# A change to a kernel

A Trainium2 kernel in raw Bass. Each change is traced through the code before it is run; then its result is given, and at the end why.

## The inputs

From the reference program:

~~~python
kernel_name = 'mk_vit_tower_d2_tok_img768_r4_dcd939'
~~~

The reference program's inputs, by name, type and shape:

~~~text
x: float32 [8, 3, 128, 128]
L0_tok_W: float32 [192, 768]
L0_tok_b: float32 [192]
L0_attn_w_inp: float32 [1, 192, 576]
L0_attn_b_inp: float32 [576]
L0_attn_w_out: float32 [1, 192, 192]
L0_attn_b_out: float32 [192]
L0_attn_omega: float32 [16, 16]
L0_ffn_Wg: float32 [192, 4]
L0_ffn_bg: float32 [4]
L0_ffn_Wge: float32 [4, 192, 8]
L0_ffn_bge: float32 [4, 8]
L0_ffn_W1: float32 [32, 192, 768]
L0_ffn_b1: float32 [32, 768]
L0_ffn_W2: float32 [32, 768, 192]
L0_ffn_b2: float32 [32, 192]
L1_attn_Wq: float32 [192, 192]
L1_attn_bq: float32 [192]
L1_attn_Wk: float32 [192, 192]
L1_attn_bk: float32 [192]
L1_attn_Wv: float32 [192, 192]
L1_attn_bv: float32 [192]
L1_attn_Wo: float32 [192, 192]
L1_attn_bo: float32 [192]
L1_ffn_gate_weight: float32 [8, 192]
L1_ffn_gate_bias: float32 [8]
L1_ffn_w1: float32 [8, 128, 192]
L1_ffn_w2: float32 [8, 192, 128]
L1_ffn_w3: float32 [8, 128, 192]
L1_ffn_sw1: float32 [128, 192]
L1_ffn_sw2: float32 [192, 128]
L1_ffn_sw3: float32 [128, 192]
~~~

## The kernel

This version passes the check below. Parts that the changes do not touch are left out, as marked.

~~~python
from contextlib import ExitStack, nullcontext
import numpy as np
import concourse.bass as bass
from concourse import mybir
F32 = mybir.dt.float32
I32 = mybir.dt.int32
U32 = mybir.dt.uint32
ALU = mybir.AluOpType
ACT = mybir.ActivationFunctionType
X = mybir.AxisListType.X
P = 128
NIMG, NCH, IMG, PATCH = 8, 3, 128, 16
SIDE = IMG // PATCH
SEQ = SIDE * SIDE
TOK = NIMG * SEQ
NT = TOK // P
IPT = P // SEQ
D = 192
DA, DB = P, D - P
PD = NCH * PATCH * PATCH
KP = PD // P
H, HD = 12, 16
HPAD = 32
HG = P // HPAD
HB = H // HG
NPAIR = H // 2
VW = HD + 1
LN_EPS = 1e-5
RFM_EPS = 1e-6
G, EG = 4, 8
NE = G * EG
HID = 768
KH = HID // P
PICKS = 4
NOV = (TOK * PICKS) // P - 1
SLOTS = (NE + NOV) * P
XW = D + DB
XR = XW + 1
RING = 4
ROUNDS = NE // RING
OV_ROUNDS = -(-NOV // RING)
OVPAD = (OV_ROUNDS + 1) * RING
E1, INTER = 8, 128
N1 = E1 + 1
BIG = 1.0e30
BANK = 512
CONST = {}
# ... lines 48 to 53 left out
NCONST = _at
def shape_constants():
    c = np.zeros((P, NCONST), np.float32)
    def put(name, a):
        c[:, CONST[name][0]:CONST[name][1]] = a
# ... lines 59 to 80 left out
def vit_tower(nc, dram, consts, out, dbg=None):
    es = ExitStack()
    with es:
        def sb(name, shape, dt=F32):
            return es.enter_context(nc.sbuf_tensor(name, shape, dt))
        def sem(name):
            return es.enter_context(nc.semaphore(name))
        x_slots = nc.dram_tensor("x_slots", ((NE + OVPAD) * P, XR), F32).ap()
        y_picks = nc.dram_tensor("y_picks", (PICKS * TOK + P, D), F32).ap()
        cst = sb("cst", [P, NCONST])
        def const(name, rows=P, cols=None):
            a, b = CONST[name]
            return cst[0:rows, a:(b if cols is None else a + cols)]
# ... lines 94 to 110 left out
        xnT = sb("xnT", [P, 2, TOK])
        wqkv0 = sb("wqkv0", [P, 2, 3 * D])
        bqk0 = sb("bqk0", [P, 3])
        bv = [sb(f"bv{a}", [P, D // 2]) for a in range(2)]
        wo = [sb(f"wo{a}", [P, 2, D]) for a in range(2)]
        bo = [sb(f"bo{a}", [P, D]) for a in range(2)]
        omega8 = sb("omega8", [HD, P // HD, HD])
        omega_bd = sb("omega_bd", [P, P])
        wqkv1 = sb("wqkv1", [P, 2, 3 * D])
# ... lines 120 to 135 left out
        attT = sb("attT", [P, NT, 2, P])
        wroute = sb("wroute", [P, 2, G + NE])
# ... lines 138 to 179 left out
        gate_rows, gate_wT, gate_b = empty_row[0:E1, 0:XW], sb("gate_wT", [P, 2, E1]), sb("gate_b", [P, E1])
        score, biased = sb("score", [P, NT, E1]), sb("biased", [P, NT, E1])
# ... lines 182 to 187 left out
        ps = es.enter_context(nc.psum_tensor("ps", [P, 8, BANK], F32))
        x_in_dma = [sem(f"x_in_dma{c}") for c in range(NCH)]
        wtok_dma, ident_dma, const_dma, attn0_dma, attn1_dma = sem("wtok_dma"), sem("ident_dma"), sem("const_dma"), sem("attn0_dma"), sem("attn1_dma")
        pads_zeroed = sem("pads_zeroed")
        x_by_col_ready = [sem(f"x_by_col_ready{c}") for c in range(NCH)]
        wtokT_mm, wtokT_sb = sem("wtokT_mm"), sem("wtokT_sb")
        patches_mm, patches_act, patches_dve = sem("patches_mm"), sem("patches_act"), sem("patches_dve")
# ... lines 195 to 197 left out
        xn_ready, xnT_mm, xnT_sb = sem("xn_ready"), sem("xnT_mm"), sem("xnT_sb")
        omega_mm, omega_sb = sem("omega_mm"), sem("omega_sb")
        qkT0_mm, qkT0_sb = sem("qkT0_mm"), sem("qkT0_sb")
        v_mm, v_sb = sem("v_mm"), sem("v_sb")
        qk_mm, feat_centred, feat_exp, qk_pad_ready = sem("qk_mm"), sem("feat_centred"), sem("feat_exp"), sem("qk_pad_ready")
        rope_sum = sem("rope_sum")
        qk_padT_mm, qk_padT_sb = sem("qk_padT_mm"), sem("qk_padT_sb")
# ... lines 205 to 207 left out
        route_dma, empty_dma, empty_ready = sem("route_dma"), sem("empty_dma"), sem("empty_ready")
# ... lines 209 to 222 left out
        gate_mm, score_ready = sem("gate_mm"), sem("score_ready")
# ... lines 224 to 226 left out
        ident = const("ident")
        def number_of_ov_tiles(engine):
            engine.wait_ge(tile_info_ready, TILE_INFO)
            return engine.value_load(ov_tiles[0:1, 0:1], min_val=0, max_val=NOV)
        def where_tile(engine, tiles, ov_round, step):
            if ov_round is None or (isinstance(ov_round, int) and ov_round * RING + step < 0):
                return nullcontext()
            return engine.If(tiles > ov_round * RING + step)
        def rounds(engine, tiles, body):
            body(0, None, True)
            with engine.Fori(1, ROUNDS - 1) as i:
                body(i, None, False)
            body(ROUNDS - 1, -1, False)
            with engine.Fori(0, OV_ROUNDS) as r:
                with engine.If(tiles > r * RING):
                    body(r + ROUNDS, r, False)
                engine.nop()
        NATTN = 8
        def load_columns(q, dst, src, done):
            q.dma_start(dst[:, 0, :], src[0:DA, :]).then_inc(done, 16)
            q.dma_start(dst[0:DB, 1, :], src[DA:D, :]).then_inc(done, 16)
        def load_bv(q, dst, src, done):
            s = src.rearrange("(j p d) -> p j d", p=2, d=HD)
            for par in range(2):
                q.dma_start(dst[par * SEQ:(par + 1) * SEQ, :].rearrange("p (j d) -> p j d", d=HD),
                            s[par:par + 1].to_broadcast([SEQ, NPAIR, HD])).then_inc(done, 16)
        def load_row(q, dst, src, done):
            q.dma_start(dst[:, :], src.unsqueeze(0).to_broadcast([P, src.shape[0]])).then_inc(done, 16)
        def patch_job(copy, n):
            c, part = n // 2, n % 2
            dst = patchesT[:, 2 * c:2 * c + 2, :].rearrange("p k (s w) -> p k s w", w=SIDE)[:, :, :, part * 4:part * 4 + 4]
            src = ps[:, PATCH_BANK[n], :].rearrange("p (w k s) -> p k s w", w=4, k=2)
            return copy(dst, src)
        def regroup_channel(copy, c):
            return copy(x_by_col[:, c].rearrange("p w (r q) -> p w r q", q=PATCH),
                        x_in[:, c, :].rearrange("p (r w q) -> p w r q", w=SIDE, q=PATCH))
        block = es.enter_context(nc.Block())
        @block.sync
        def _(sp):
            xv = dram["x"].rearrange("b c (hp hh r) w -> c hh b hp (r w)", hp=SIDE, hh=2)
            for c in range(NCH):
                for hh in range(2):
                    sp.dma_start(x_in[hh * SEQ:(hh + 1) * SEQ, c, :], xv[c, hh]).then_inc(x_in_dma[c], 16)
            sp.dma_start(cst[:, P:NCONST], consts[:, P:NCONST]).then_inc(const_dma, 16)
            load_row(sp, btok[:, :], dram["L0_tok_b"], attn0_dma)
            load_columns(sp, wqkv0, dram["L0_attn_w_inp"][0], attn0_dma)
            sp.dma_start(bqk0[:, :], dram["L0_attn_b_inp"][0:2 * D].rearrange("(c p) -> p c", p=P), allow_slow_non_contiguous=True).then_inc(attn0_dma, 16)
            load_bv(sp, bv[0], dram["L0_attn_b_inp"][2 * D:3 * D], attn0_dma)
            sp.dma_start(omega8[:, :, :], dram["L0_attn_omega"].unsqueeze(1).to_broadcast([HD, P // HD, HD])).then_inc(attn0_dma, 16)
            load_columns(sp, wo[0], dram["L0_attn_w_out"][0], attn0_dma)
            load_row(sp, bo[0], dram["L0_attn_b_out"], attn0_dma)
            w1v = wqkv1[:, :, :]
            for n, name in enumerate(("L1_attn_Wq", "L1_attn_Wk", "L1_attn_Wv")):
                load_columns(sp, w1v[:, :, n * D:(n + 1) * D], dram[name], attn1_dma)
            load_row(sp, bqk1[:, 0:D], dram["L1_attn_bq"], attn1_dma)
            load_row(sp, bqk1[:, D:2 * D], dram["L1_attn_bk"], attn1_dma)
            load_bv(sp, bv[1], dram["L1_attn_bv"], attn1_dma)
            load_columns(sp, wo[1], dram["L1_attn_Wo"], attn1_dma)
            load_row(sp, bo[1], dram["L1_attn_bo"], attn1_dma)
            pw = dram["L0_ffn_Wge"].rearrange("g d e -> d g e")
            for c, (a, b) in enumerate(((0, DA), (DA, D))):
                sp.dma_start(wroute[0:b - a, c, 0:G], dram["L0_ffn_Wg"][a:b, :]).then_inc(route_dma, 16)
                sp.dma_start(wroute[0:b - a, c, G:G + NE].rearrange("p (g e) -> p g e", g=G), pw[a:b]).then_inc(route_dma, 16)
            sp.dma_start(broute[:, 0:G], dram["L0_ffn_bg"].unsqueeze(0).to_broadcast([P, G])).then_inc(route_dma, 16)
            sp.dma_start(broute[:, G:G + NE], dram["L0_ffn_bge"].rearrange("g e -> (g e)").unsqueeze(0).to_broadcast([P, NE])).then_inc(route_dma, 16)
            sp.dma_start(b1_rows[:, :], dram["L0_ffn_b1"]).then_inc(route_dma, 16)
            sp.dma_start(b2_rows[:, :], dram["L0_ffn_b2"]).then_inc(route_dma, 16)
            sp.wait_ge(empty_ready, 2)
            sp.dma_start(x_slots[0:SLOTS, :].rearrange("(r p) c -> p r c", p=P), empty_row[:, :].unsqueeze(1).to_broadcast([P, SLOTS // P, XR])).then_inc(empty_dma, 16)
            def load_expert(e, u, done):
                one = bass.ds(e, 1)
                w1d = dram["L0_ffn_W1"][one, :, :].rearrange("a d m -> (a d) m")
                sp.dma_start(w1[:, u, :], w1d[0:DA, :]).then_inc(done, 16)
                sp.dma_start(w1_tail[0:DB, u, :], w1d[DA:D, 0:HID // 2]).then_inc(done, 16)
                sp.dma_start(w1_tail[DB:P, u, :], w1d[DA:D, HID // 2:HID]).then_inc(done, 16)
                sp.dma_start(w2[:, u], dram["L0_ffn_W2"][one, :, :].rearrange("a (c p) d -> p (a c) d", p=P)).then_inc(done, 16)
            def load_rows(tile, u, done):
                sp.dma_start(x_rows[:, u, :], x_slots[bass.ds(tile * P, P), :]).then_inc(done, 16)
            for u in range(RING):
                load_expert(u, u, w_dma[u])
            sp.wait_ge(embed_mm, NT)
            for m, (name, shared) in enumerate((("L1_ffn_w1", "L1_ffn_sw1"), ("L1_ffn_w3", "L1_ffn_sw3"))):
                tail = slice(m * DB, (m + 1) * DB)
                sp.dma_start(w13_raw[:, 0, m, :], dram[shared][:, 0:DA]).then_inc(ffn_dma, 16)
                sp.dma_start(w13_raw_tail[:, 0, tail], dram[shared][:, DA:D]).then_inc(ffn_dma, 16)
                w = dram[name].rearrange("e i d -> i e d")
                sp.dma_start(w13_raw[:, 1:N1, m, :], w[:, :, 0:DA]).then_inc(ffn_dma, 16)
                sp.dma_start(w13_raw_tail[:, 1:N1, tail], w[:, :, DA:D]).then_inc(ffn_dma, 16)
            sp.dma_start(w2_raw[:, 0, :], dram["L1_ffn_sw2"][0:DA, :]).then_inc(ffn_dma, 16)
            sp.dma_start(w2_raw_tail[:, 0, :], dram["L1_ffn_sw2"][DA:D, :]).then_inc(ffn_dma, 16)
            w = dram["L1_ffn_w2"].rearrange("e d i -> d e i")
            sp.dma_start(w2_raw[:, 1:N1, :], w[0:DA]).then_inc(ffn_dma, 16)
            sp.dma_start(w2_raw_tail[:, 1:N1, :], w[DA:D]).then_inc(ffn_dma, 16)
            sp.wait_ge(empty_dma, 16)
            sp.dma_start(gate_rows[:, 0:D], dram["L1_ffn_gate_weight"]).then_inc(ffn_dma, 16)
            sp.dma_start(gate_rows[:, D:XW], dram["L1_ffn_gate_weight"][:, DA:D]).then_inc(ffn_dma, 16)
            load_row(sp, gate_b, dram["L1_ffn_gate_bias"], ffn_dma)
            sp.wait_ge(scatter_dma, 16 * PICKS * NT)
# ... lines 325 to 410 left out
        def _(act):
# ... lines 412 to 414 left out
            def turned_tokens(r):
                act.wait_ge(moments, (r + 1) * NT)
                act.activation(rstd[:, :, 0], mv[:, :, 1], ACT.Sqrt, bias=const("ln_eps")).then_inc(deviation, 1)
                for t in range(NT):
                    act.wait_ge(xnT_mm, r * NT + t + 1)
                    act.copy(xnT[:, :, t * P:(t + 1) * P], ps[:, 2 * t + 1, 0:2 * P].rearrange("p (c n) -> p c n", c=2)).then_inc(xnT_sb, 1)
# ... lines 421 to 433 left out
            def attention(a):
                for t in range(NT):
                    act.wait_ge(qk_padT_mm, NT * a + t + 1)
                    bank = TURN_BANK[a][t]
                    act.copy(qk_padT[:, t].rearrange("p (b j) n -> p b (j n)", b=2), ps[:, bank:bank + 2, 0:HB * P]).then_inc(qk_padT_sb, 1)
                if a == 1:
                    for t in range(NT):
                        act.wait_ge(centred, t + 1)
                        act.activation(probs[:, t].rearrange("p h k -> p (h k)"), probs[:, t].rearrange("p h k -> p (h k)"),
                                       ACT.Exp, scale=float(HD) ** -0.5).then_inc(probs_exp, 1)
                for t in range(NT):
                    act.wait_ge(probsT_mm, NT * a + t + 1)
                    act.copy(probsT[:, t].rearrange("p (b j) n -> p b (j n)", b=2), ps[:, 2 * t:2 * t + 2, 0:NPAIR // 2 * P]).then_inc(probsT_sb, 1)
                for t in range(NT):
                    act.wait_ge(attT_mm, NT * a + t + 1)
                    act.copy(attT[:, t], ps[:, 2 * t + 1, 0:2 * P].rearrange("p (c n) -> p c n", c=2)).then_inc(attT_sb, 1)
            attention(0)
            turned_tokens(1)
# ... lines 452 to 467 left out
            act.wait_ge(ffn_wT_mm, N1 + 1)
            act.copy(gate_wT[:, :, :].rearrange("p c e -> p (c e)"), ps[:, 2, 0:2 * E1]).then_inc(ffn_w13T_sb, 1)
            tiles = number_of_ov_tiles(act)
            def gelus(i, ov_round, first):
                for u in range(RING):
                    tile = i * RING + u
                    with where_tile(act, tiles, ov_round, u):
                        act.wait_ge(up_mm, tile + 1)
                        for c in range(KH):
                            last = act.activation(hidden[:, u % 2, c, :], ps[:, 2 + 2 * (u % 2) + c // 3, (c % 3) * P:(c % 3 + 1) * P], ACT.Gelu,
                                                  bias=b1T[:, c, bass.ds(tile, 1)])
                        last.then_inc(gelu_done, 1)
            rounds(act, tiles, gelus)
            turned_tokens(2)
            attention(1)
            turned_tokens(3)
            act.wait_ge(gate_mm, 1)
            act.activation(score[:, :, :].rearrange("p t e -> p (t e)"), ps[:, 4, 0:NT * E1], ACT.Sigmoid).then_inc(score_ready, 1)
            def silus(n, u, first=False):
                act.wait_ge(up1_mm, n + 1)
                if not first:
                    act.wait_ge(gated_ready, n - 1)
                act.activation(silu[:, u, :], ps[:, 2 * u, :], ACT.Silu).then_inc(silu_done, 1)
# ... lines 491 to 497 left out
        def _(pe):
            pe.wait_ge(ident_dma, 16)
            pe.wait_ge(wtok_dma, 32)
            for k in range(KP):
                o = (k % 2) * D
                nc.tensor.transpose(ps[:, k // 2, o:o + DA], wtok[:, 0, k * P:(k + 1) * P], ident)
                nc.tensor.transpose(ps[:, k // 2, o + DA:o + D], wtok[0:DB, 1, k * P:(k + 1) * P], ident[0:DB, 0:DB]).then_inc(wtokT_mm, 1)
            for n in range(2 * NCH):
                c, part = n // 2, n % 2
# ... lines 507 to 523 left out
            def turn_tokens(r):
                for t in range(NT):
                    pe.wait_ge(xn_ready, r * NT + t + 1)
                    for c in range(2):
                        last = nc.tensor.transpose(ps[:, 2 * t + 1, c * P:(c + 1) * P], xn[:, t, c * P:(c + 1) * P], ident)
                    last.then_inc(xnT_mm, 1)
            def values(wv):
                w = wv.rearrange("p c (j q d) -> p c q j d", q=2, d=HD)
                for b in range(NIMG):
                    for q in range(2):
                        dst = ps[q * SEQ:(q + 1) * SEQ, 6 + b // 4, (b % 4) * (D // 2):(b % 4 + 1) * (D // 2)]
                        for c, rows in ((0, DA), (1, DB)):
                            last = nc.tensor.matmul(dst, xnT[0:rows, c, b * SEQ:(b + 1) * SEQ], w[0:rows, c, q],
                                                    start=(c == 0), stop=(c == 1))
                    if b % 4 == 3:
                        last.then_inc(v_mm, 1)
            def attention(a):
                for t in range(NT):
                    pe.wait_ge(qk_pad_ready, NT * a + t + 1)
                    if a == 0 and t == 1:
                        pe.wait_ge(v_sb, 4)
                    if TURN_BANK[a][t] in TURN_BANK[a][:t]:
                        pe.wait_ge(qk_padT_sb, NT * a + TURN_BANK[a].index(TURN_BANK[a][t]) + 1)
                    if a == 1 and t == 2:
                        pe.wait_ge(qk_biased, NT)
                    for j in range(2 * HB):
                        last = nc.tensor.transpose(ps[:, TURN_BANK[a][t] + j // HB, (j % HB) * P:(j % HB + 1) * P],
                                                   qk_pad[:, t].rearrange("p h f -> p (h f)")[:, j * P:(j + 1) * P], ident)
                    last.then_inc(qk_padT_mm, 1)
                for t in range(NT):
                    if t == 0:
                        pe.wait_ge(qk_padT_sb, NT * a + (3 if a else 1))
                    if t == 1:
                        pe.wait_ge(qk_padT_sb, NT * a + NT)
                        pe.wait_ge(v_sb, 4 * (a + 1))
                    if t >= 2:
                        pe.wait_ge(scores_read, NT * a + t - 1)
                    for i in range(HG):
                        for j in range(HB):
                            for b in range(IPT):
                                rows, cols = slice(i * HPAD, i * HPAD + HD), slice(b * SEQ, (b + 1) * SEQ)
                                last = nc.tensor.matmul(ps[b * SEQ:(b + 1) * SEQ, 4 * (t % 2) + i, j * SEQ:(j + 1) * SEQ],
                                                        qk_padT[rows, t, j, cols], qk_padT[rows, t, HB + j, cols], start=True, stop=True)
                    last.then_inc(scores_mm, 1)
                for t in range(NT):
                    pe.wait_ge(scores_read, NT * a + (3 if t < 2 else 4))
                    if a == 1:
                        pe.wait_ge(probs_exp, t + 1)
                    for j in range(NPAIR):
                        last = nc.tensor.transpose(ps[:, 2 * t + j // 3, (j % 3) * P:(j % 3 + 1) * P],
                                                   probs[:, t, 2 * j:2 * j + 2, :].rearrange("p h k -> p (h k)"), ident)
                    last.then_inc(probsT_mm, 1)
                pe.wait_ge(v_sb, 4 * (a + 1))
                for t in range(NT):
                    pe.wait_ge(probsT_sb, NT * a + t + 1)
                    for b in range(IPT):
                        for j in range(NPAIR):
                            last = nc.tensor.matmul(ps[b * SEQ:(b + 1) * SEQ, 2 * t, j * 2 * VW:(j + 1) * 2 * VW],
                                                    probsT[:, t, j, b * SEQ:(b + 1) * SEQ], v_bd[:, IPT * t + b, j, :], start=True, stop=True)
                    last.then_inc(att_mm, 1)
                for t in range(NT):
                    pe.wait_ge(att_ready, NT * a + t + 1)
                    for c in range(2):
                        last = nc.tensor.transpose(ps[:, 2 * t + 1, c * P:(c + 1) * P], att[:, t, c * P:(c + 1) * P], ident)
                    last.then_inc(attT_mm, 1)
                for t in range(NT):
                    pe.wait_ge(attT_sb, NT * a + t + 1)
                    for c, rows in ((0, DA), (1, DB)):
                        last = nc.tensor.matmul(ps[:, 2 * t, 0:D], attT[0:rows, t, c, :], wo[a][0:rows, c, :], start=(c == 0), stop=(c == 1))
                    last.then_inc(proj_mm, 1)
            turn_tokens(0)
            pe.wait_ge(attn0_dma, 16 * ATTN0_LOADS)
            pe.wait_ge(xnT_sb, NT)
            for c in range(3):
                for k, rows in ((0, DA), (1, DB)):
                    last = nc.tensor.matmul(ps[:, c, :], wqkv0[0:rows, k, c * P:(c + 1) * P], xnT[0:rows, k, :], start=(k == 0), stop=(k == 1))
                last.then_inc(qkT0_mm, 1)
            values(wqkv0[:, :, 2 * D:3 * D])
            nc.tensor.transpose(ps[:, 3, 0:HD], omega8[:, :, :].rearrange("f h d -> f (h d)"), ident[0:HD, 0:HD]).then_inc(omega_mm, 1)
            pe.wait_ge(omega_sb, 1)
            pe.wait_ge(qkT0_sb, 3)
            for t in range(NT):
                for c in range(3):
                    last = nc.tensor.matmul(ps[:, t, c * P:(c + 1) * P], qkT0[:, c, t * P:(t + 1) * P], omega_bd[:, :], start=True, stop=True)
                last.then_inc(qk_mm, 1)
            attention(0)
            turn_tokens(1)
            pe.wait_ge(route_dma, 16 * ROUTE_LOADS)
            for t in range(NT):
                pe.wait_ge(xnT_sb, NT + t + 1)
                for k, rows in ((0, DA), (1, DB)):
                    last = nc.tensor.matmul(ps[:, 0, t * (G + NE):(t + 1) * (G + NE)], xnT[0:rows, k, t * P:(t + 1) * P], wroute[0:rows, k, :],
                                            start=(k == 0), stop=(k == 1))
            last.then_inc(logits_mm, 1)
            for c in range(KH):
                nc.tensor.transpose(ps[:, 5, c * NE:(c + 1) * NE], b1_rows[:, c * P:(c + 1) * P], ident[0:NE, 0:NE])
            pe.wait_ge(chosen_ready, 1)
            seen = ps[:, 2, 0:(NT + 1) * NE].rearrange("p (t e) -> p t e", e=NE)
            nc.tensor.matmul(seen[:, 0:NT], const("before"), chosen[:, :, :], start=True, stop=False)
# ... lines 623 to 630 left out
            pe.wait_ge(extra_col_ready, 1)
            nc.tensor.matmul(ps[0:NE, 4, 0:1], const("before", NE, NE), extra_col[:, :], start=True, stop=True).then_inc(extra_at_mm, 1)
            pe.wait_ge(ov_onehot_ready, 1)
            for c in range(KH):
                nc.tensor.matmul(ps[:, 5, 256 + c * NOV:256 + (c + 1) * NOV], b1_rows[:, c * P:(c + 1) * P], ov_onehot[:, :], start=True, stop=True)
            nc.tensor.matmul(ps[0:1, 5, 384:384 + NOV], const("row", NE), ov_onehot[:, :], start=True, stop=True).then_inc(ov_mm, 1)
            pe.wait_ge(comb_ready, 1)
            for t in range(NT):
# ... lines 639 to 664 left out
            def rows_in(i, u):
                pe.wait_ge(x_dma[u], 16 * (i + 1))
                for c in range(2):
                    last = nc.tensor.transpose(ps[:, u % 2, c * P:(c + 1) * P], x_rows[:, u, c * P:(c + 1) * P], ident)
                last.then_inc(rowsT_mm, 1)
# ... lines 670 to 699 left out
            pe.wait_ge(y_ready, tiles + NE)
            turn_tokens(2)
            pe.wait_ge(attn1_dma, 16 * ATTN1_LOADS)
            for t in range(NT):
                pe.wait_ge(xnT_sb, 2 * NT + (NT if t == 3 else t + 1))
                for k, rows in ((0, DA), (1, DB)):
                    last = nc.tensor.matmul(ps[:, t, 0:2 * D], xnT[0:rows, k, t * P:(t + 1) * P], wqkv1[0:rows, k, 0:2 * D], start=(k == 0), stop=(k == 1))
                last.then_inc(qk_mm, 1)
            values(wqkv1[:, :, 2 * D:3 * D])
            attention(1)
            turn_tokens(3)
            for t in range(NT):
                pe.wait_ge(xnT_sb, 3 * NT + t + 1)
                for k, rows in ((0, DA), (1, DB)):
                    last = nc.tensor.matmul(ps[:, 4, t * E1:(t + 1) * E1], xnT[0:rows, k, t * P:(t + 1) * P], gate_wT[0:rows, k, :], start=(k == 0), stop=(k == 1))
            last.then_inc(gate_mm, 1)
            def up1(n, u, first=False):
                if not first:
                    pe.wait_ge(gated_ready, n - 1)
                w, wt = w13T[:, n], w13T_tail[:, n]
                for m in range(2):
                    nc.tensor.matmul(ps[:, 2 * u + m, :], w[:, m, :], xnT[:, 0, :], start=True, stop=False)
                for m in range(2):
                    rows = slice(m * DB, (m + 1) * DB)
                    last = nc.tensor.matmul(ps[:, 2 * u + m, :], wt[rows, :], xnT[rows, 1, :], start=False, stop=True)
                last.then_inc(up1_mm, 1)
            def down1(n, u, first=False):
                pe.wait_ge(gated_ready, n + 1)
                if not first:
                    pe.wait_ge(summed, n - 1)
                w = w2T[:, n]
                for t in range(NT):
                    last = nc.tensor.matmul(ps[:, 6 - 2 * u + t // 2, (t % 2) * D:(t % 2 + 1) * D], gated[:, u, t * P:(t + 1) * P], w, start=True, stop=True)
                last.then_inc(down1_mm, 1)
            up1(0, 0, True)
            up1(1, 1, True)
            down1(0, 0, True)
            pe.wait_ge(score_ready, 1)
            up1(2, 0)
            down1(1, 1, True)
            for i in range(1, N1 // 2):
# ... lines 741 to 746 left out
        def _(dve):
            steps = [0]
            def step(ins):
                steps[0] += 1
                ins.then_inc(dve_step, 1)
                return steps[0]
            def after(n):
                dve.wait_ge(dve_step, n)
            def layer_norm(r):
                dve.wait_ge(deviation, r + 1)
                after(step(dve.reciprocal(rstd[:, :, 0], rstd[:, :, 0])))
                for t in range(NT):
                    dve.tensor_scalar(xn[:, t, 0:D], h[:, t], mv[:, t, 0:1], rstd[:, t], ALU.subtract, ALU.mult)
                    dve.tensor_scalar(xn[:, t, D:XW], h[:, t, DA:D], mv[:, t, 0:1], rstd[:, t], ALU.subtract, ALU.mult).then_inc(xn_ready, 1)
            def token_moments(r, t):
                dve.wait_ge(h_ready, r * NT + t + 1)
                after(step(dve.bn_stats(stats[:, t], h[:, t])))
                dve.bn_aggr(mv[:, t], stats[:, t]).then_inc(moments, 1)
            def values_out(a):
                for g in range(2):
                    dve.wait_ge(v_mm, 2 * a + g + 1)
                    for q in range(2):
                        rows = slice(q * SEQ, (q + 1) * SEQ)
                        dve.tensor_tensor(v_bd[rows, 4 * g:4 * g + 4, :, q * VW:q * VW + HD],
                                          ps[rows, 6 + g, 0:2 * D].rearrange("p (b j d) -> p b j d", b=4, d=HD),
                                          bv[a][rows, :].rearrange("p (j d) -> p j d", d=HD).unsqueeze(1).to_broadcast([SEQ, 4, NPAIR, HD]),
                                          ALU.add).then_inc(v_sb, 1)
            def attention(a):
                for t in range(NT):
                    dve.wait_ge(scores_mm, NT * a + t + 1)
                    src = ps[:, 4 * (t % 2):4 * (t % 2) + 4, 0:HB * SEQ].rearrange("p i (j k) -> p i j k", j=HB)
                    dst = probs[:, t].rearrange("p (j i) k -> p i j k", i=HG)
                    mask = const("future" if a else "causal").unsqueeze(1).unsqueeze(1).to_broadcast([P, HG, HB, SEQ])
                    dve.tensor_tensor(dst, src, mask, ALU.add if a else ALU.mult).then_inc(scores_read, 1)
                    if a == 1:
                        dve.wait_ge(scores_read, NT * a + t + 1)
                        after(step(dve.tensor_reduce(rowmax[:, t], probs[:, t], X, ALU.max)))
                        dve.tensor_tensor(probs[:, t], probs[:, t], rowmax[:, t].unsqueeze(2).to_broadcast([P, H, SEQ]), ALU.subtract).then_inc(centred, 1)
                for t in range(NT):
                    dve.wait_ge(att_mm, NT * a + t + 1)
                    o = ps[:, 2 * t, 0:H * VW].rearrange("p (h c) -> p h c", c=VW)
                    if a == 0:
                        after(step(dve.tensor_scalar(rden[:, t], o[:, :, HD], RFM_EPS * HD, None, ALU.add)))
                        after(step(dve.reciprocal(rden[:, t], rden[:, t])))
                    else:
                        after(step(dve.reciprocal(rden[:, t], o[:, :, HD])))
                    dve.tensor_tensor(att[:, t, 0:D].rearrange("p (h c) -> p h c", c=HD), o[:, :, 0:HD],
                                      rden[:, t].unsqueeze(2).to_broadcast([P, H, HD]), ALU.mult).then_inc(att_ready, 1)
                for t in range(NT):
                    dve.wait_ge(proj_mm, NT * a + t + 1)
                    dve.wait_ge(hb_ready, NT * a + t + 1)
                    dve.tensor_tensor(h[:, t], ps[:, 2 * t, 0:D], hb[:, t], ALU.add).then_inc(h_ready, 1)
                    token_moments(2 * a + 1, t)
            dve.wait_ge(x_in_dma[0], 32)
            regroup_channel(dve.tensor_copy, 0).then_inc(x_by_col_ready[0], 1)
            for c in range(KP // 2):
                dve.wait_ge(wtokT_mm, 2 * c + 2)
# ... lines 804 to 806 left out
            for n in range(1, 2 * NCH, 2):
                dve.wait_ge(patches_mm, n + 1)
                patch_job(dve.tensor_copy, n).then_inc(patches_dve, 1)
            dve.wait_ge(attn0_dma, 16 * ATTN0_LOADS)
            for t in range(NT):
                dve.wait_ge(embed_mm, t + 1)
                dve.tensor_tensor(h[:, t], ps[:, t % 3, 0:D], btok[:, :], ALU.add).then_inc(h_ready, 1)
                token_moments(0, t)
            layer_norm(0)
            dve.wait_ge(pads_zeroed, 5)
            values_out(0)
            dve.wait_ge(omega_mm, 1)
            dve.tensor_tensor(omega_bd[:, :].rearrange("p (h f) -> p h f", f=HD),
                              ps[:, 3, 0:HD].unsqueeze(1).to_broadcast([P, P // HD, HD]),
                              const("headblock").unsqueeze(2).to_broadcast([P, P // HD, HD]), ALU.mult).then_inc(omega_sb, 1)
            for t in range(NT):
                dve.wait_ge(qk_mm, t + 1)
                s = ps[:, t, 0:2 * D].rearrange("p (h f) -> p h f", f=HD)
                step(dve.tensor_reduce(fsum[:, t], s, X, ALU.add))
# ... lines 826 to 828 left out
                after(step(dve.tensor_scalar(foff[:, t, H:2 * H], fsum[:, t, H:2 * H], 0.5, fmax[:, t], ALU.mult, ALU.add)))
                dve.tensor_tensor(turned[:, t].rearrange("p (h f) -> p h f", f=HD), s,
                                  foff[:, t].unsqueeze(2).to_broadcast([P, 2 * H, HD]), ALU.subtract).then_inc(feat_centred, 1)
            attention(0)
            layer_norm(1)
            dve.wait_ge(route_dma, 16 * ROUTE_LOADS)
            dve.wait_ge(logits_mm, 1)
            lg = ps[:, 0, 0:NT * (G + NE)].rearrange("p (t c) -> p t c", t=NT)
            step(dve.tensor_tensor(ggl[:, :, :], lg[:, :, 0:G], broute[:, 0:G].unsqueeze(1).to_broadcast([P, NT, G]), ALU.add))
            after(step(dve.tensor_tensor(gel[:, :, :].rearrange("p (t g) e -> p t (g e)", t=NT), lg[:, :, G:G + NE],
                                         broute[:, G:G + NE].unsqueeze(1).to_broadcast([P, NT, NE]), ALU.add)))
            def top2(jobs):
                def each(ins):
                    after([step(ins(*job)) for job in jobs][-1])
                for r in range(2):
# ... lines 844 to 852 left out
                    if r == 0:
                        each(lambda v, hot, work, rest, best, at, n: dve.scalar_tensor_tensor(
                            out=rest, in0=hot[0], scalar=-BIG, in1=v, op0=ALU.mult, op1=ALU.add))
            def group_job(values):
                return (values, [pick_g[:, r] for r in range(2)], work_g[:, :, :], rest_g[:, :, :],
                        [best[:, r, 0:NT] for r in range(2)], first_of[:, 0:NT], G)
# ... lines 859 to 864 left out
            def by_expert(x):
                return x.rearrange("p t g -> p (t g)").unsqueeze(2).to_broadcast([P, NT * G, EG])
# ... lines 867 to 872 left out
            count, place = ps[:, 2, NT * NE:(NT + 1) * NE], ps[:, 2, 0:NT * NE].rearrange("p (t e) -> p t e", t=NT)
            def extra_tiles(dst, src):
                after(step(dve.tensor_scalar(dst, src, float(P), None, ALU.is_gt)))
                for m in range(2, NT):
                    ins = dve.scalar_tensor_tensor(out=dst, in0=src, scalar=float(m * P), in1=dst, op0=ALU.is_gt, op1=ALU.add)
                    if m < NT - 1:
                        after(step(ins))
                return ins
# ... lines 881 to 887 left out
            def take(dst, values):
                after(step(dve.tensor_tensor(picked[:, :, :].rearrange("p (k t) e -> p k (t e)", k=PICKS),
                                             pick[:, :, :, :].rearrange("p k t e -> p k (t e)"),
                                             values.rearrange("p t e -> p (t e)").unsqueeze(1).to_broadcast([P, PICKS, NT * NE]), ALU.mult)))
                return dve.tensor_reduce(dst, picked[:, :, :], X, ALU.add)
# ... lines 893 to 926 left out
            def rows_out(i, u):
                dve.wait_ge(rowsT_mm, i * RING + u + 1)
                dve.tensor_copy(x_rowsT[:, u % 2], ps[:, u % 2, 0:2 * P].rearrange("p (c n) -> p c n", c=2)).then_inc(rowsT_sb, 1)
            def results(i, ov_round, first):
                for u in range(RING):
                    with where_tile(dve, tiles, ov_round, u):
                        with where_tile(dve, tiles, ov_round, u + 2):
                            rows_out(i + (u + 2) // RING, (u + 2) % RING)
                        dve.wait_ge(down_mm, i * RING + u + 1)
                        if not first:
                            dve.wait_ge(y_dma[u], 16 * i)
                        dve.tensor_copy(y_rows[:, u, :], ps[:, 6 + u % 2, 0:D]).then_inc(y_ready, 1)
# ... lines 939 to 958 left out
            def rotate(t):
                x2 = turned[:, t].rearrange("p (m n r) -> p m n r", m=2, r=2)
                s2 = rope_swap[:, t, 0:2 * D].rearrange("p (m n r) -> p m n r", m=2, r=2)
                sin = const("rope_sin").rearrange("p (n r) -> p n r", r=2)
                dve.wait_ge(qk_biased, t + 1)
                for r in range(2):
                    n = step(dve.tensor_tensor(s2[:, :, :, r], x2[:, :, :, 1 - r], sin[:, :, r].unsqueeze(1).to_broadcast([P, 2, D // 2]), ALU.mult))
                after(n)
                dve.wait_ge(rope_cos_part, t + 1)
                dve.tensor_tensor(qk_pad[:, t, :, 0:HD], fexp[:, t], rope_swap[:, t, 0:2 * D].rearrange("p (h f) -> p h f", f=HD), ALU.add).then_inc(qk_pad_ready, 1)
# ... lines 969 to 992 left out
            after(step(dve.tensor_tensor(cw[:, :, :], cw[:, :, :], score_sum[:, :].unsqueeze(2).to_broadcast([P, NT, E1]), ALU.mult)))
            def gate_product(n, u, first=False):
                dve.wait_ge(silu_done, n + 1)
                if not first:
                    dve.wait_ge(down1_mm, n - 1)
                dve.tensor_tensor(gated[:, u, :], silu[:, u, :], ps[:, 2 * u + 1, :], ALU.mult).then_inc(gated_ready, 1)
            def add_expert(n, u):
                dve.wait_ge(down1_mm, n + 1)
                dve.wait_ge(summed, n)
                for t in range(NT):
                    ins = dve.scalar_tensor_tensor(out=h[:, t], in0=ps[:, 6 - 2 * u + t // 2, (t % 2) * D:(t % 2 + 1) * D],
                                                   scalar=cw[:, t, bass.ds(n - 1, 1)], in1=h[:, t], op0=ALU.mult, op1=ALU.add)
                ins.then_inc(summed, 1)
# ... lines 1006 to 1020 left out
            add_expert(N1 - 1, 0)
TILE_INFO = 2
W_LOADS = 4
ROUTE_LOADS = 4 + 4
TURN_BANK = ((4, 6, 4, 6), (4, 0, 2, 4))
PATCH_BANK = [3, 4, 5, 6, 7, 3]
ATTN0_LOADS = 1 + 2 + 1 + 2 + 1 + 2 + 1
ATTN1_LOADS = 6 + 2 + 2 + 2 + 1
LAST_H = 4
FFN_LOADS = 8 + 4 + 3
_INS = ['x', 'L0_tok_W', 'L0_tok_b', 'L0_attn_w_inp', 'L0_attn_b_inp', 'L0_attn_w_out', 'L0_attn_b_out', 'L0_attn_omega',
# ... lines 1032 to 1034 left out
def kernel(**inputs):
# ... lines 1036 to 1038 left out
    arrays, dram = {}, {}
    for name in _INS:
        a = np.ascontiguousarray(inputs[name])
        arrays[f"in_{name}"] = a
        dram[name] = nc.dram_tensor(f"in_{name}", a.shape, F32, kind="ExternalInput").ap()
    arrays["shape_constants"] = shape_constants()
    consts = nc.dram_tensor("shape_constants", (P, NCONST), F32, kind="ExternalInput").ap()
    out = nc.dram_tensor("out", (NIMG, SEQ, D), F32, kind="ExternalOutput").ap()
# ... lines 1047 to 1049 left out
~~~

## The check

Each version is built for the chip and then run in the instruction-level simulator with its race detector on. The run must end, and the outputs must be finite and agree with the reference within bounds. A version can fail by a data race, a semaphore race, a deadlock, NaN or inf, wrong values, a read of memory that it has not written, or a refusal by the build. The simulator fills memory that was never written with NaN and refuses most reads of bytes that still belong to an earlier tile.

## Change 1, to the kernel above

~~~diff
--- before.py
+++ after.py
@@ -188,7 +188,7 @@
         ps = es.enter_context(nc.psum_tensor("ps", [P, 8, BANK], F32))
         x_in_dma = [sem(f"x_in_dma{c}") for c in range(NCH)]
         wtok_dma, ident_dma, const_dma, attn0_dma, attn1_dma = sem("wtok_dma"), sem("ident_dma"), sem("const_dma"), sem("attn0_dma"), sem("attn1_dma")
-        pads_zeroed = sem("pads_zeroed")
+        pads_zeroed, wo_zeroed = sem("pads_zeroed"), sem("wo_zeroed")
         x_by_col_ready = [sem(f"x_by_col_ready{c}") for c in range(NCH)]
         wtokT_mm, wtokT_sb = sem("wtokT_mm"), sem("wtokT_sb")
         patches_mm, patches_act, patches_dve = sem("patches_mm"), sem("patches_act"), sem("patches_dve")
@@ -245,6 +245,9 @@
         def load_columns(q, dst, src, done):
             q.dma_start(dst[:, 0, :], src[0:DA, :]).then_inc(done, 16)
             q.dma_start(dst[0:DB, 1, :], src[DA:D, :]).then_inc(done, 16)
+        def load_columns_twice(q, dst, src, done):
+            load_columns(q, dst, src, done)
+            q.dma_start(dst[DB:P, 1, :], src[DA:D, :]).then_inc(done, 16)
         def load_bv(q, dst, src, done):
             s = src.rearrange("(j p d) -> p j d", p=2, d=HD)
             for par in range(2):
@@ -269,7 +272,7 @@
                     sp.dma_start(x_in[hh * SEQ:(hh + 1) * SEQ, c, :], xv[c, hh]).then_inc(x_in_dma[c], 16)
             sp.dma_start(cst[:, P:NCONST], consts[:, P:NCONST]).then_inc(const_dma, 16)
             load_row(sp, btok[:, :], dram["L0_tok_b"], attn0_dma)
-            load_columns(sp, wqkv0, dram["L0_attn_w_inp"][0], attn0_dma)
+            load_columns_twice(sp, wqkv0, dram["L0_attn_w_inp"][0], attn0_dma)
             sp.dma_start(bqk0[:, :], dram["L0_attn_b_inp"][0:2 * D].rearrange("(c p) -> p c", p=P), allow_slow_non_contiguous=True).then_inc(attn0_dma, 16)
             load_bv(sp, bv[0], dram["L0_attn_b_inp"][2 * D:3 * D], attn0_dma)
             sp.dma_start(omega8[:, :, :], dram["L0_attn_omega"].unsqueeze(1).to_broadcast([HD, P // HD, HD])).then_inc(attn0_dma, 16)
@@ -277,16 +280,16 @@
             load_row(sp, bo[0], dram["L0_attn_b_out"], attn0_dma)
             w1v = wqkv1[:, :, :]
             for n, name in enumerate(("L1_attn_Wq", "L1_attn_Wk", "L1_attn_Wv")):
-                load_columns(sp, w1v[:, :, n * D:(n + 1) * D], dram[name], attn1_dma)
+                load_columns_twice(sp, w1v[:, :, n * D:(n + 1) * D], dram[name], attn1_dma)
             load_row(sp, bqk1[:, 0:D], dram["L1_attn_bq"], attn1_dma)
             load_row(sp, bqk1[:, D:2 * D], dram["L1_attn_bk"], attn1_dma)
             load_bv(sp, bv[1], dram["L1_attn_bv"], attn1_dma)
             load_columns(sp, wo[1], dram["L1_attn_Wo"], attn1_dma)
             load_row(sp, bo[1], dram["L1_attn_bo"], attn1_dma)
             pw = dram["L0_ffn_Wge"].rearrange("g d e -> d g e")
-            for c, (a, b) in enumerate(((0, DA), (DA, D))):
-                sp.dma_start(wroute[0:b - a, c, 0:G], dram["L0_ffn_Wg"][a:b, :]).then_inc(route_dma, 16)
-                sp.dma_start(wroute[0:b - a, c, G:G + NE].rearrange("p (g e) -> p g e", g=G), pw[a:b]).then_inc(route_dma, 16)
+            for rows, c, (a, b) in ((slice(0, DA), 0, (0, DA)), (slice(0, DB), 1, (DA, D)), (slice(DB, P), 1, (DA, D))):
+                sp.dma_start(wroute[rows, c, 0:G], dram["L0_ffn_Wg"][a:b, :]).then_inc(route_dma, 16)
+                sp.dma_start(wroute[rows, c, G:G + NE].rearrange("p (g e) -> p g e", g=G), pw[a:b]).then_inc(route_dma, 16)
             sp.dma_start(broute[:, 0:G], dram["L0_ffn_bg"].unsqueeze(0).to_broadcast([P, G])).then_inc(route_dma, 16)
             sp.dma_start(broute[:, G:G + NE], dram["L0_ffn_bge"].rearrange("g e -> (g e)").unsqueeze(0).to_broadcast([P, NE])).then_inc(route_dma, 16)
             sp.dma_start(b1_rows[:, :], dram["L0_ffn_b1"]).then_inc(route_dma, 16)
@@ -482,7 +485,8 @@
             attention(1)
             turned_tokens(3)
             act.wait_ge(gate_mm, 1)
-            act.activation(score[:, :, :].rearrange("p t e -> p (t e)"), ps[:, 4, 0:NT * E1], ACT.Sigmoid).then_inc(score_ready, 1)
+            act.activation(score[:, :, :].rearrange("p (t b) e -> p b t e", b=2), ps[:, 4:6, 0:NT // 2 * E1].rearrange("p b (t e) -> p b t e", e=E1),
+                           ACT.Sigmoid).then_inc(score_ready, 1)
             def silus(n, u, first=False):
                 act.wait_ge(up1_mm, n + 1)
                 if not first:
@@ -529,19 +533,20 @@
                     last.then_inc(xnT_mm, 1)
             def values(wv):
                 w = wv.rearrange("p c (j q d) -> p c q j d", q=2, d=HD)
+                def dst(b, q):
+                    return ps[q * SEQ:(q + 1) * SEQ, 6 + b // 4, (b % 4) * (D // 2):(b % 4 + 1) * (D // 2)]
                 for b in range(NIMG):
                     for q in range(2):
-                        dst = ps[q * SEQ:(q + 1) * SEQ, 6 + b // 4, (b % 4) * (D // 2):(b % 4 + 1) * (D // 2)]
-                        for c, rows in ((0, DA), (1, DB)):
-                            last = nc.tensor.matmul(dst, xnT[0:rows, c, b * SEQ:(b + 1) * SEQ], w[0:rows, c, q],
-                                                    start=(c == 0), stop=(c == 1))
-                    if b % 4 == 3:
-                        last.then_inc(v_mm, 1)
+                        nc.tensor.matmul(dst(b, q), xnT[:, 0, b * SEQ:(b + 1) * SEQ], w[:, 0, q], start=(b % 4 == 0), stop=False, skip_group_check=True)
+                for k in range(NIMG // 2):
+                    for b in (k, k + 4):
+                        rows = slice(b // 4 * DB, (b // 4 + 1) * DB)
+                        for q in range(2):
+                            last = nc.tensor.matmul(dst(b, q), xnT[rows, 1, b * SEQ:(b + 1) * SEQ], w[rows, 1, q], start=False, stop=True, skip_group_check=True)
+                last.then_inc(v_mm, 2)
             def attention(a):
                 for t in range(NT):
                     pe.wait_ge(qk_pad_ready, NT * a + t + 1)
-                    if a == 0 and t == 1:
-                        pe.wait_ge(v_sb, 4)
                     if TURN_BANK[a][t] in TURN_BANK[a][:t]:
                         pe.wait_ge(qk_padT_sb, NT * a + TURN_BANK[a].index(TURN_BANK[a][t]) + 1)
                     if a == 1 and t == 2:
@@ -552,7 +557,7 @@
                     last.then_inc(qk_padT_mm, 1)
                 for t in range(NT):
                     if t == 0:
-                        pe.wait_ge(qk_padT_sb, NT * a + (3 if a else 1))
+                        pe.wait_ge(qk_padT_sb, NT * a + (3 if a else NT))
                     if t == 1:
                         pe.wait_ge(qk_padT_sb, NT * a + NT)
                         pe.wait_ge(v_sb, 4 * (a + 1))
@@ -586,34 +591,37 @@
                     for c in range(2):
                         last = nc.tensor.transpose(ps[:, 2 * t + 1, c * P:(c + 1) * P], att[:, t, c * P:(c + 1) * P], ident)
                     last.then_inc(attT_mm, 1)
+                pe.wait_ge(wo_zeroed, 2)
                 for t in range(NT):
                     pe.wait_ge(attT_sb, NT * a + t + 1)
-                    for c, rows in ((0, DA), (1, DB)):
-                        last = nc.tensor.matmul(ps[:, 2 * t, 0:D], attT[0:rows, t, c, :], wo[a][0:rows, c, :], start=(c == 0), stop=(c == 1))
+                    for c in range(2):
+                        last = nc.tensor.matmul(ps[:, 2 * t, 0:D], attT[:, t, c, :], wo[a][:, c, :], start=(c == 0), stop=(c == 1))
                     last.then_inc(proj_mm, 1)
             turn_tokens(0)
             pe.wait_ge(attn0_dma, 16 * ATTN0_LOADS)
             pe.wait_ge(xnT_sb, NT)
+            nc.tensor.transpose(ps[:, 3, 0:HD], omega8[:, :, :].rearrange("f h d -> f (h d)"), ident[0:HD, 0:HD]).then_inc(omega_mm, 1)
             for c in range(3):
-                for k, rows in ((0, DA), (1, DB)):
-                    last = nc.tensor.matmul(ps[:, c, :], wqkv0[0:rows, k, c * P:(c + 1) * P], xnT[0:rows, k, :], start=(k == 0), stop=(k == 1))
-                last.then_inc(qkT0_mm, 1)
-            values(wqkv0[:, :, 2 * D:3 * D])
-            nc.tensor.transpose(ps[:, 3, 0:HD], omega8[:, :, :].rearrange("f h d -> f (h d)"), ident[0:HD, 0:HD]).then_inc(omega_mm, 1)
+                nc.tensor.matmul(ps[:, c, :], wqkv0[:, 0, c * P:(c + 1) * P], xnT[:, 0, :], start=True, stop=False)
+            for c in range(3):
+                rows = slice(c % 2 * DB, (c % 2 + 1) * DB)
+                nc.tensor.matmul(ps[:, c, :], wqkv0[rows, 1, c * P:(c + 1) * P], xnT[rows, 1, :], start=False, stop=True).then_inc(qkT0_mm, 1)
             pe.wait_ge(omega_sb, 1)
             pe.wait_ge(qkT0_sb, 3)
             for t in range(NT):
                 for c in range(3):
                     last = nc.tensor.matmul(ps[:, t, c * P:(c + 1) * P], qkT0[:, c, t * P:(t + 1) * P], omega_bd[:, :], start=True, stop=True)
                 last.then_inc(qk_mm, 1)
+            values(wqkv0[:, :, 2 * D:3 * D])
             attention(0)
             turn_tokens(1)
             pe.wait_ge(route_dma, 16 * ROUTE_LOADS)
             for t in range(NT):
                 pe.wait_ge(xnT_sb, NT + t + 1)
-                for k, rows in ((0, DA), (1, DB)):
-                    last = nc.tensor.matmul(ps[:, 0, t * (G + NE):(t + 1) * (G + NE)], xnT[0:rows, k, t * P:(t + 1) * P], wroute[0:rows, k, :],
-                                            start=(k == 0), stop=(k == 1))
+                nc.tensor.matmul(ps[:, t, 0:G + NE], xnT[:, 0, t * P:(t + 1) * P], wroute[:, 0, :], start=True, stop=False)
+            for t in range(NT):
+                rows = slice(t % 2 * DB, (t % 2 + 1) * DB)
+                last = nc.tensor.matmul(ps[:, t, 0:G + NE], xnT[rows, 1, t * P:(t + 1) * P], wroute[rows, 1, :], start=False, stop=True)
             last.then_inc(logits_mm, 1)
             for c in range(KH):
                 nc.tensor.transpose(ps[:, 5, c * NE:(c + 1) * NE], b1_rows[:, c * P:(c + 1) * P], ident[0:NE, 0:NE])
@@ -700,18 +708,24 @@
             pe.wait_ge(y_ready, tiles + NE)
             turn_tokens(2)
             pe.wait_ge(attn1_dma, 16 * ATTN1_LOADS)
-            for t in range(NT):
-                pe.wait_ge(xnT_sb, 2 * NT + (NT if t == 3 else t + 1))
-                for k, rows in ((0, DA), (1, DB)):
-                    last = nc.tensor.matmul(ps[:, t, 0:2 * D], xnT[0:rows, k, t * P:(t + 1) * P], wqkv1[0:rows, k, 0:2 * D], start=(k == 0), stop=(k == 1))
-                last.then_inc(qk_mm, 1)
+            for pair in range(0, NT, 2):
+                for t in (pair, pair + 1):
+                    pe.wait_ge(xnT_sb, 2 * NT + (NT if t == 3 else t + 1))
+                    nc.tensor.matmul(ps[:, t, 0:2 * D], xnT[:, 0, t * P:(t + 1) * P], wqkv1[:, 0, 0:2 * D], start=True, stop=False)
+                for t in (pair, pair + 1):
+                    rows = slice(t % 2 * DB, (t % 2 + 1) * DB)
+                    nc.tensor.matmul(ps[:, t, 0:2 * D], xnT[rows, 1, t * P:(t + 1) * P], wqkv1[rows, 1, 0:2 * D], start=False, stop=True).then_inc(qk_mm, 1)
             values(wqkv1[:, :, 2 * D:3 * D])
             attention(1)
             turn_tokens(3)
+            def gate_out(t):
+                return ps[:, 4 + t % 2, t // 2 * E1:(t // 2 + 1) * E1]
             for t in range(NT):
                 pe.wait_ge(xnT_sb, 3 * NT + t + 1)
-                for k, rows in ((0, DA), (1, DB)):
-                    last = nc.tensor.matmul(ps[:, 4, t * E1:(t + 1) * E1], xnT[0:rows, k, t * P:(t + 1) * P], gate_wT[0:rows, k, :], start=(k == 0), stop=(k == 1))
+                nc.tensor.matmul(gate_out(t), xnT[:, 0, t * P:(t + 1) * P], gate_wT[:, 0, :], start=(t < 2), stop=False, skip_group_check=True)
+            for t in range(NT):
+                rows = slice(t % 2 * DB, (t % 2 + 1) * DB)
+                last = nc.tensor.matmul(gate_out(t), xnT[rows, 1, t * P:(t + 1) * P], gate_wT[rows, 1, :], start=False, stop=True, skip_group_check=True)
             last.then_inc(gate_mm, 1)
             def up1(n, u, first=False):
                 if not first:
@@ -797,6 +811,8 @@
                     dve.wait_ge(hb_ready, NT * a + t + 1)
                     dve.tensor_tensor(h[:, t], ps[:, 2 * t, 0:D], hb[:, t], ALU.add).then_inc(h_ready, 1)
                     token_moments(2 * a + 1, t)
+            for a in range(2):
+                dve.memset(wo[a][DB:P, 1, :], 0.0).then_inc(wo_zeroed, 1)
             dve.wait_ge(x_in_dma[0], 32)
             regroup_channel(dve.tensor_copy, 0).then_inc(x_by_col_ready[0], 1)
             for c in range(KP // 2):
@@ -813,8 +829,6 @@
                 dve.tensor_tensor(h[:, t], ps[:, t % 3, 0:D], btok[:, :], ALU.add).then_inc(h_ready, 1)
                 token_moments(0, t)
             layer_norm(0)
-            dve.wait_ge(pads_zeroed, 5)
-            values_out(0)
             dve.wait_ge(omega_mm, 1)
             dve.tensor_tensor(omega_bd[:, :].rearrange("p (h f) -> p h f", f=HD),
                               ps[:, 3, 0:HD].unsqueeze(1).to_broadcast([P, P // HD, HD]),
@@ -829,11 +843,13 @@
                 after(step(dve.tensor_scalar(foff[:, t, H:2 * H], fsum[:, t, H:2 * H], 0.5, fmax[:, t], ALU.mult, ALU.add)))
                 dve.tensor_tensor(turned[:, t].rearrange("p (h f) -> p h f", f=HD), s,
                                   foff[:, t].unsqueeze(2).to_broadcast([P, 2 * H, HD]), ALU.subtract).then_inc(feat_centred, 1)
+            dve.wait_ge(pads_zeroed, 5)
+            values_out(0)
             attention(0)
             layer_norm(1)
             dve.wait_ge(route_dma, 16 * ROUTE_LOADS)
             dve.wait_ge(logits_mm, 1)
-            lg = ps[:, 0, 0:NT * (G + NE)].rearrange("p (t c) -> p t c", t=NT)
+            lg = ps[:, 0:NT, 0:G + NE]
             step(dve.tensor_tensor(ggl[:, :, :], lg[:, :, 0:G], broute[:, 0:G].unsqueeze(1).to_broadcast([P, NT, G]), ALU.add))
             after(step(dve.tensor_tensor(gel[:, :, :].rearrange("p (t g) e -> p t (g e)", t=NT), lg[:, :, G:G + NE],
                                          broute[:, G:G + NE].unsqueeze(1).to_broadcast([P, NT, NE]), ALU.add)))
@@ -1021,11 +1037,11 @@
             add_expert(N1 - 1, 0)
 TILE_INFO = 2
 W_LOADS = 4
-ROUTE_LOADS = 4 + 4
-TURN_BANK = ((4, 6, 4, 6), (4, 0, 2, 4))
+ROUTE_LOADS = 6 + 4
+TURN_BANK = ((4, 0, 4, 0), (4, 0, 2, 4))
 PATCH_BANK = [3, 4, 5, 6, 7, 3]
-ATTN0_LOADS = 1 + 2 + 1 + 2 + 1 + 2 + 1
-ATTN1_LOADS = 6 + 2 + 2 + 2 + 1
+ATTN0_LOADS = 1 + 3 + 1 + 2 + 1 + 2 + 1
+ATTN1_LOADS = 9 + 2 + 2 + 2 + 1
 LAST_H = 4
 FFN_LOADS = 8 + 4 + 3
 _INS = ['x', 'L0_tok_W', 'L0_tok_b', 'L0_attn_w_inp', 'L0_attn_b_inp', 'L0_attn_w_out', 'L0_attn_b_out', 'L0_attn_omega',
~~~

### Trace

1. Inventory, in diff order.
 - New semaphore `wo_zeroed`.
 - `load_columns_twice` adds a load into rows 64..127 of chunk 1. It is used for `wqkv0` (`attn0_dma`) and for three pieces of `wqkv1` (`attn1_dma`); `wroute` gets rows 64..127 too (`route_dma`).
 - ACT's sigmoid now reads `ps[:, 4:6, 0:16]`.
 - `values` issues all K=128 parts first, then K=64 parts on alternating row halves. Banks 6 and 7, `v_mm` +2 once.
 - PE `attention`: the `v_sb` wait at a=0, t=1 is gone; the first scores wait is NT for a=0; the output projection uses K=128 behind `wo_zeroed`.
 - The omega transpose (bank 3) moves ahead of the qkT0 matmuls; `values` moves after the qk matmuls.
 - Routing logits go to banks 0..3. L1 qk runs in pairs. The gate goes to banks 4 and 5.
 - DVE: two memsets, `values_out(0)` and the `pads_zeroed` wait move later, `lg` is reshaped.
 - Constants: `ROUTE_LOADS`, `TURN_BANK[0]`, `ATTN0_LOADS`, `ATTN1_LOADS`.

2. Load counts. attn0: btok 1, wqkv0 3, bqk0 1, bv 2, omega8 1, wo 2, bo 1 = 11, and the constant is 1+3+1+2+1+2+1 = 11. attn1: 9+2+2+2+1 = 16, matching. Route: three iterations of two, plus broute 2, b1 and b2 = 10 = 6+4. All match.

3. Does `xnT` hold a tail in rows 64..127 of chunk 1? `layer_norm` writes `xn[:, t, D:XW]` from `h[:, t, DA:D]`, columns 192..255. The transpose of columns 128..255 therefore puts the tail in rows 0..63 and again in 64..127. Weights with the doubled load line up with it, so each half gives the same K=64 product.

4. `values`. b=0 starts bank 6 with q=0 on partitions 0..63 and q=1 on 64..127; b=4 does the same in bank 7. The Trainium skill's PSUM page says a first matmul clears bits over the bank times the quadrants it writes, so b=1..3 with `start=False` overwrite their own 96 columns. The second pass adds: k=0 takes b=0 (rows 0..63, bank 6), then b=4 (rows 64..127, bank 7), and the last trip takes b=3 and b=7. Different row halves never meet in one bank. `v_mm` goes 0, 2, 4; the waits 1 and 2 pass at 2, after every matmul.

5. Omega and qkT0. Bank 3 last held xnT t=1, and `xnT_sb` ≥ 4 covers its copy. qk t=3 writes bank 3 only after `omega_sb`. qkT0 halves go to banks 0 (low), 1 (high), 2 (low), each after its full-row start. No bank sees two row halves.

6. `TURN_BANK[0] = (4, 0, 4, 0)`. Transposes for t=1 write banks 0 and 1, which held the qk sums of t=0 and 1. `qk_pad_ready` ≥ 2 follows the centring of both tiles. t=2 waits `qk_padT_sb` ≥ 1, t=3 waits ≥ 2. Scores t=0 (banks 0..3) wait for 4 copies; t=1 (banks 4..7) wait for `v_sb` ≥ 4, which follows the reads of banks 6 and 7. The removed wait has no bank left to protect.

7. Does the moved `pads_zeroed` wait expose the pads of `qk_pad`? PE used to inherit it through `omega_sb`. The zeroing and the a=0 writer of `qk_pad` are in left-out lines, so this stays undecided. For `v_bd` and `att`, DVE still waits before `values_out(0)` and `attention(0)`.

8. Output projection. The memsets write `wo[a][64:128, 1, :]`, disjoint from the DMA into rows 0..63, and PE waits for both. `attT` rows 64..127 come from `att` columns 192..255, which the kernel before already transposed. A passing run rules out an unwritten read there, and the zero weights cancel finite pads.

9. Routing logits. `turn_tokens(1)` leaves banks 1, 3, 5, 7 with tiles 0, 1, 2, 3. t=1 writes bank 1 after `xnT_sb` ≥ NT+2, past tile 0's copy. t=3 writes bank 3 after NT+4, past tile 1's copy. Banks 0 and 2 held projections, read by DVE before `layer_norm(1)`. `seen` in bank 2 waits for `chosen_ready`, whose DVE producer depends on the logits in the intended dataflow. Both `lg` slices keep shapes [128, 4, 4] and [128, 4, 32].

10. L1 qk pairs. t=0: bank 0 after 2NT+1. t=1: bank 1 after 2NT+2, past tile 0's copy. t=2: bank 2 after +3. t=3: bank 3 after +4. `qk_mm` still gets four increments, each after its own finishing half.

11. Gate arithmetic. t=0 and t=2 use bank 4 columns 0..7 and 8..15; t=1 and t=3 do the same in bank 5. The starts are at t=0 and t=1 only. The sigmoid's `(t b)` with b=2 maps b to t%2 and the inner index to t//2, so values would land in the right score slots.

12. Is bank 5 free when gate t=1 writes it? `turn_tokens(3)` runs immediately before, with destination `ps[:, 2 * t + 1, c * P:(c + 1) * P]`: tile 0 bank 1, tile 1 bank 3, tile 2 bank 5, tile 3 bank 7. ACT copies `ps[:, 2 * t + 1, 0:2 * P]` in that order, each adding 1 to `xnT_sb`, from 12 up: tile 0 gives 13, tile 1 gives 14, tile 2 gives 15.
 Gate t=0 waits 13 and writes bank 4, which is not among these. Gate t=1 waits `3 * NT + t + 1` = 14 and then writes `ps[:, 5, 0:8]` with `start=True`. At 14 only tiles 0 and 1 are copied; tile 2's copy of `ps[:, 5, 0:256]` produces 15, which PE asks for only at gate t=2.

13. Can another line order that pair? PE's last action before the gate is the tile 3 transpose, which waits `xn_ready` from DVE, not on ACT. ACT's tile 2 copy waits `xnT_mm` 15, raised before the gate matmuls, and nothing makes it precede gate t=1. The bytes overlap in columns 0..7 on all 128 partitions, and the PSUM page also counts a TensorE write against a ScalarE read in one bank and quadrant as a collision. The earlier kernel put all gate outputs in bank 4, outside the turn banks. The pair is unordered, and if the write comes first, tile 2's transposed values are damaged.

14. Ranking. The bank 5 overlap is fixed by printed lines and missing on every schedule. The `qk_pad` pad question comes earlier but rests on left-out lines, and would also be a data race. Wrong values would only be a consequence. Forecast: the race detector reports PE's gate t=1 write against ACT's tile 2 copy in bank 5.

Verdict before the run: it fails with a data race (chance of passing: 4 in 100).

### Result

The version failed with a data race.

~~~text
PsumBankConflict: PSUM bank conflict (core 0): Activation READ(ps) and the earlier PE WRITE(ps) both use PSUM bank 5, partitions 0-31, and nothing orders them: the earlier instruction is PE instruction #1368 and engine Activation is only synchronized with PE instructions through #1364.
Prior Instruction I-3254 :  PE Matmult wait:S[xnT_sb]>=14 out=[dt.float32@ps_set+2560:[[4096, 128], [1, 8]]] in=[dt.float32@gate_wT_set:[[16, 128], [1, 8]], dt.float32@xnT_set+128:[[1024, 128], [1, 128]]] start_tensor_calc=True stop_tensor_calc=False tile_size=(128, 128) tile_position=(0, 0) 
Current Instruction I-1759 : ACT TensorCopy wait:S[xnT_mm]>=15 out=[dt.float32@xnT_set+256:[[1024, 128], [512, 2], [1, 128]]] in=[dt.float32@ps_set+2560:[[4096, 128], [1, 256]]]  update:S[xnT_sb]++1
~~~

## Trying a fix

Steps 12 and 13 found this. I-3254 is PE's gate t=1 write into bank 5, released at `xnT_sb` 14; I-1759 is ACT's tile 2 copy, waiting for `xnT_mm` 15. That copy has to finish, raising `xnT_sb` to 15, before gate t=1 writes.

~~~diff
--- before.py
+++ after.py
@@ -722,5 +722,5 @@
                 return ps[:, 4 + t % 2, t // 2 * E1:(t // 2 + 1) * E1]
             for t in range(NT):
-                pe.wait_ge(xnT_sb, 3 * NT + t + 1)
+                pe.wait_ge(xnT_sb, 3 * NT + (3 if t == 1 else t + 1))
                 nc.tensor.matmul(gate_out(t), xnT[:, 0, t * P:(t + 1) * P], gate_wT[:, 0, :], start=(t < 2), stop=False, skip_group_check=True)
             for t in range(NT):
~~~

Gate t=1 now waits for 15, after tile 2's copy out of bank 5. All four transposes are issued before the gate, so the wait cannot deadlock. Gate t=3 already waits for 16, and the printed routing and L1 qk banks are free at their waits. The earlier attention stages ran without a report. Among what remains is a fault after the gate, such as wrong scores or sums, which the sigmoid layout and `score_ready` wait make unlikely. Chance of passing: 91 in 100.

The patched version passed the check.

The pass confirms that the wait for 15 at gate t=1 closes the bank 5 conflict in the simulator, and that no later fault was hidden behind it; the patched version was not run on a chip. The patch cures the fault at its one place. It keeps the gate in banks 4 and 5, and gives up only the overlap of gate t=1's first matmul with ACT's tile 2 copy.

## Why change 1 failed

The deciding rule is on the Trainium skill's PSUM page: two engines may not use one bank and quadrant at the same time, so something has to order such a pair.

Before the change all gate outputs sat in bank 4, which `turn_tokens` does not use, so a wait that counted one copy per tile was enough.

A chip is exposed too. A late copy reads columns 0..7 already overwritten, and simultaneous accesses collide.

The trace in hindsight. Step 12 decided it, with the counts 13, 14 and 15 against the wait of 14; step 13 excluded another ordering. Both hold.

Step 7 (pads of `qk_pad`) rested on left-out lines. The patched version keeps the moved `pads_zeroed` wait and passes, so the doubt is settled for the simulator and not for a chip. Step 8's finite pads in `att` and step 9's path to `chosen_ready` also leaned on unprinted lines, and the patched version keeps both.

To carry over. When matmul outputs are spread over more PSUM banks, list which banks still hold results that another engine has to read, transposes among them, and find for each new write what orders it after the last read of its bank. Where that is a count, compare the value waited for with the value that the copy out of that bank produces. When an output moves to another bank, check also which later writer reuses that bank before its reader is done.
